# A change to a kernel

A Trainium2 kernel in raw Bass. Each change is traced through the code before it is run; then its result is given, and at the end why.

## The inputs

From the reference program:

~~~python
kernel_name = 'mk_gnn_preln_d2_gnn_r16_4a58ac'
~~~

The reference program's inputs, by name, type and shape:

~~~text
x: float32 [5000, 64]
src: int32 [165000]
dst: int32 [165000]
edge_attr_64: float32 [165000, 64]
edge_weight: float32 [165000]
L0_gnn_encW: float32 [64, 64]
L0_gnn_encb: float32 [64]
L0_gnn_eencW: float32 [64, 64]
L0_gnn_eencb: float32 [64]
L0_gnn_convW1: float32 [4, 64, 128]
L0_gnn_convb1: float32 [4, 128]
L0_gnn_convLnG: float32 [4, 128]
L0_gnn_convLnB: float32 [4, 128]
L0_gnn_convW2: float32 [4, 128, 64]
L0_gnn_convb2: float32 [4, 64]
L0_gnn_t: float32 [4]
L0_gnn_normG: float32 [4, 64]
L0_gnn_normB: float32 [4, 64]
L0_gnn_linW: float32 [64, 64]
L0_gnn_linb: float32 [64]
~~~

## The kernel

This version passes the check below. Parts that the changes do not touch are left out, as marked.

~~~python
from contextlib import ExitStack
import concourse.bass as bass
from concourse import mybir
F32 = mybir.dt.float32
BF16 = mybir.dt.bfloat16
I32 = mybir.dt.int32
ALU = mybir.AluOpType
ACT = mybir.ActivationFunctionType
AX_X = mybir.AxisListType.X
P = 128
N, D, E, L = 5000, 64, 165000, 4
D2 = 2 * D
NT = N // 125
NPAD = P * NT
K = 12
W = P * K
NW = 54
HALF = NW * W
EPAD = 2 * HALF
GT = 4
NG = K // GT
# ... lines 22 to 26 left out
CTILE = 108
# ... lines 28 to 39 left out
XT = 5
# ... lines 41 to 50 left out
def gnn(nc, x, src, dst, edge_attr, edge_weight, encW, encb, eencW, eencb, W1, b1, lnG, lnB, W2, b2,
# ... lines 52 to 64 left out
    with ExitStack() as whole:
        def sb(name, shape, dt=F32, ctx=whole):
            return ctx.enter_context(nc.sbuf_tensor(name, shape, dt))[tuple([slice(None)] * len(shape))]
# ... lines 68 to 93 left out
        zl = whole.enter_context(nc.psum_tensor("zl", [P, W], F32))[:, :]
        rx = whole.enter_context(nc.psum_tensor("rx", [P, W], F32))[:, :]
        turn = whole.enter_context(nc.psum_tensor("turn", [P, 1024], F32))[:, :]
        ps = [bank[:, i * 512:(i + 1) * 512] for bank, count in ((zl, 3), (rx, 3), (turn, 2)) for i in range(count)]
        with ExitStack() as c:
# ... lines 99 to 113 left out
            before = sb("before", [P, NT], F32, c)
            has = sb("has", [P, NT], F32, c)
            rows = sb("rows", [P, NT, CTILE], F32, c)
# ... lines 117 to 138 left out
            dst_f, pen_f, tlast_ps, bcnt_ok, bcnt_ps, tiles_ok, cnt_ok = (
                sem(f"has_{n}") for n in ("dstf", "penf", "tlastps", "bcnt", "bcntps", "tiles", "cnt"))
# ... lines 141 to 149 left out
            with nc.Block() as block:
                @block.sync
                def _(sp):
# ... lines 153 to 155 left out
                    sp.dma_start(dflat_i[P - 1:P, 0:FLAT_REAL], dst[real:E].unsqueeze(0)).then_inc(in_dst, 16)
# ... lines 157 to 169 left out
                    sp.dma_start(run_pen[EPAD:EPAD + 16].unsqueeze(0), pen_end[:, :]).then_inc(out_pen, 16)
                    sp.wait_ge(out_pen, 32)
                    sp.dma_start(cpen_b[:, :], run_pen[HALF:HALF + 1].unsqueeze(0)).then_inc(in_cpen, 16)
# ... lines 173 to 179 left out
                    sp.dma_start(before[0:1, 1:NT], cnt_tab[0:NT - 1].unsqueeze(0)).then_inc(in_cnt, 16)
# ... lines 181 to 184 left out
                def _(g):
# ... lines 186 to 200 left out
                    g.dma_start(dprev[0:1, 1:FLAT], dst_flat[0:FLAT - 1].unsqueeze(0)).then_inc(in_prev, 16)
# ... lines 202 to 209 left out
                    g.tensor_tensor(xn[:, :, :], xn[:, :, :], stats[:, 2, :].unsqueeze(2).broadcast_to(per_node),
                                    ALU.mult).then_inc(norm_g, 1)
# ... lines 212 to 216 left out
                def _(a):
# ... lines 218 to 220 left out
                    with nc.allow_non_contiguous_dma("columns of parameters, once"):
                        a.dma_start(attrB[0:D, :], eencb.unsqueeze(1)).then_inc(in_par, 16)
                        a.dma_start(attrB[D:D2, :], eencb.unsqueeze(1)).then_inc(in_par, 16)
# ... lines 224 to 226 left out
                    a.dma_start(W1s[D:D + 1, :, :], b1.unsqueeze(0)).then_inc(in_par, 16)
# ... lines 228 to 249 left out
                    for k in range(NC_CHUNK):
                        for half in range(2):
# ... lines 252 to 254 left out
                            a.activation(xnT[:, half, :], ps[4 + half][0:D, :], ACT.Relu).then_inc(xnT_sb, 1)
                    a.wait_ge(in_par, 16 * 17)
                @block.tensor
                def _(pe):
# ... lines 259 to 283 left out
                    pe.matmul(ps[0][:, 0:2], ones[:, :], b_cnt[:, :], start=True, stop=True).then_inc(bcnt_ps, 1)
                @block.vector
                def _(v):
# ... lines 287 to 299 left out
                    v.tensor_tensor(tdiag[:, :, :], ends.broadcast_to([P, CPART, P]),
                                    ident.unsqueeze(1).broadcast_to([P, CPART, P]), ALU.mult).then_inc(tdiag_ok, 1)
                    for i in range(3):
                        v.wait_ge(tlast_ps, i + 1)
                        v.tensor_copy(tlast_b[:, i * 512:(i + 1) * 512], ps[1 + i][:, :]).then_inc(tlast_sb, 1)
# ... lines 305 to 309 left out
                    for n in range(SIGNED[0]):
                        link(v.tensor_scalar(junk[:, :], tlast_b[:, :], node[:, n:n + 1], None, ALU.is_le, ALU.add,
                                             accum_out=cnt_t[:, n:n + 1]))
                        if n == 0:
                            v.wait_ge(in_x, 16)
                            link(v.tensor_reduce(stats[:, 0, :], h_cur[:, :, :], AX_X, ALU.add))
                            v.tensor_scalar(stats[:, 0, :], stats[:, 0, :], 1.0 / D, None, ALU.mult).then_inc(norm_v, 1)
# ... lines 317 to 336 left out
                    v.tensor_scalar(pen[:, :], junk[:, 0:FLAT], -0.5, 2.0 * BIG, ALU.add, ALU.mult).then_inc(pen_f, 1)
                    v.wait_ge(pen_f, 1)
                    for k in range(NC_CHUNK):
                        v.wait_ge(enc_ps, k + 1)
                        v.tensor_tensor(h_cur[:, k * CT:(k + 1) * CT, :], ps[6].rearrange("p (t d) -> p t d", d=D),
                                        encbs.unsqueeze(1).broadcast_to([P, CT, D]), ALU.add).then_inc(enc_sb, 1)
# ... lines 343 to 362 left out
                    v.scalar_tensor_tensor(out=cnt_r[:, :], in0=cnt_t[:, :], scalar=float(CTILE), in1=cnt_r[:, :],
                                           op0=ALU.mult, op1=ALU.add).then_inc(cnt_ok, 1)
# ... lines 365 to 373 left out
                    link(v.scalar_tensor_tensor(out=cnt_t[:, :], in0=cnt_r[:, :], scalar=-1.0 - ZROW, in1=has[:, :],
                                                op0=ALU.add, op1=ALU.mult))
                    link(v.tensor_scalar(cnt_t[:, :], cnt_t[:, :], float(ZROW), None, ALU.add))
                    link(v.tensor_copy(last_idx[:, :], cnt_t[:, :]))
        with ExitStack() as c:
            xg = [sb(f"xg{i}", [P, K, 2, D], F32, c) for i in range(2)]
            ea = [sb(f"ea{i}", [P, 2, K, D], F32, c) for i in range(2)]
            at = sb("at", [P, NG, GC], F32, c)
# ... lines 382 to 429 left out
            xg_in = [[sem(f"xg_in{i}_{gr}") for gr in range(NG)] for i in range(2)]
# ... lines 431 to 445 left out
            BU = 2 * NG
            Z0, U0, L0, M0, S0, BP0, BS0, A0, D0 = 2 * NG, NG, 2, 2, 2, 2 * BU, BU + 1, 2, 1
            PAIRS = NW // 2
            with nc.Block() as block:
                @block.sync
                def _(sp):
# ... lines 452 to 454 left out
                    def load(g, w, b, parts=P):
                        sp.wait_ge(z_ps, NG * g + NG - NG * 2 + Z0)
# ... lines 457 to 485 left out
                    for n, (dest, lst) in enumerate(((src_flat, src_n), (src_tile, src_t), (wgt_tile, wgt_n), (lo_tile, lo_t),
                                                     (hi_tile, hi_t))):
                        sp.dma_start(dest.rearrange(tiled, i=W), lst[:, :]).then_inc(out_lists, 16)
                    with sp.Fori(0, L) as l:
                        with sp.Fori(0, PAIRS - 2) as i:
# ... lines 491 to 501 left out
                        for b in range(2):
                            sp.wait_ge(st_out[b], 32 * PAIRS * (l + 1) + 32)
# ... lines 504 to 518 left out
                    for b in range(2):
                        sp.wait_ge(idx_in[b], 32 * (PAIRS * L + 1))
                        sp.wait_ge(ea_in[b], 32 * (PAIRS * L + 1))
                        sp.wait_ge(rp_in[b], 32 * (PAIRS * L + 1))
                @block.gpsimd
                def _(g_):
                    def window(g, i, l, b):
                        g_.wait_ge(idx_in[b], 32 * (l * PAIRS + i + 1))
                        g_.sem_inc(gather_go, 1)
                        for k in range(K):
                            if k % GT == 0:
                                g_.wait_ge(z_ps, NG * g + k // GT + 1 - NG * 2 + Z0)
                                g_.sem_inc(gather_go, 1)
                            for h in range(2):
                                g_.indirect_dma_start(xg[b][:, k, h, :], None, h_tab[:, :], bass.IndirectOffsetOnAxis(
                                    ap=idx[b][:, h, k:k + 1], axis=0)).then_inc(xg_in[b][k // GT], 16)
                    with g_.Fori(0, L) as l:
                        g_.wait_ge(tab_out, 16 * MC * l + 16)
                        g_.sem_inc(gather_go, 1)
                        with g_.Fori(0, PAIRS) as i:
                            for b in range(2):
                                window(l * NW + 2 * i + b, i, l, b)
                        for b in range(2):
                            g_.wait_ge(st_out[b], 32 * PAIRS * (l + 1) + 32)
# ... lines 543 to 547 left out
                def _(pe):
                    pe.sem_inc(z_ps, Z0)
                    pe.sem_inc(back_ps, BP0)
                    def forward(g, i, l, b):
                        pe.wait_ge(ea_in[b], 32 * (l * PAIRS + i + 1))
                        for gr in range(NG):
                            pe.wait_ge(at_sb, NG * g + gr + 1 - 2 + A0)
                            if gr == 0:
                                pe.wait_ge(back_sb, BU * (g - 1) + BS0)
                            for j in range(GT):
                                for h in range(2):
                                    ins = pe.matmul(ps[6 + (b + gr) % 2][h * D:(h + 1) * D, j * P:(j + 1) * P],
                                                    ea[b][:, h, gr * GT + j, :], ident[:, :], start=True, stop=True)
                            ins.then_inc(at_ps, 1)
                        pe.wait_ge(diff_ok, g + D0)
                        for gr in range(NG):
                            pe.wait_ge(at_sb, NG * g + gr + 1 + A0)
                            pe.matmul(ps[gr][:, :], attrW[:, :], at[:, gr, :], start=True, stop=True)
                            pe.wait_ge(xg_in[b][gr], 32 * GT * (l * PAIRS + i + 1))
                            for j in range(GT):
                                ins = pe.matmul(ps[gr][:, j * P:(j + 1) * P],
                                                xg[b][:, gr * GT + j, :, :].rearrange("p h d -> p (h d)"), ident[:, :],
                                                start=False, stop=True, skip_group_check=True)
                            ins.then_inc(z_ps, 1)
                    def back(g, b):
                        for r in range(BU):
                            gr, s_ = r % NG, r // NG
                            if r == 0:
                                pe.wait_ge(den_ok, g + 1)
                            if r == NG:
# ... lines 578 to 580 left out
                            for j in range(GT):
                                ins = pe.transpose(ps[6 + (b + r) % 2][:, j * P:(j + 1) * P], sum_v[:, gr * GT + j, :],
                                                   ident[:, :])
                            ins.then_inc(back_ps, 1)
                    with pe.Fori(0, L) as l:
                        g0 = l * NW
                        forward(g0, 0, l, 0)
                        with pe.Fori(0, PAIRS - 1) as i:
# ... lines 589 to 592 left out
                        forward(g0 + NW - 1, PAIRS - 1, l, 1)
# ... lines 594 to 597 left out
                        for j in range(4):
                            ins = pe.matmul(ps[3][0:1, j * P:(j + 1) * P], carry[:, j:j + 1], ident[:, :],
                                            start=True, stop=True)
                        ins.then_inc(prow_ps, 1)
                        pe.wait_ge(u_ok, NG * (g0 + NW) + U0)
                        pe.wait_ge(patched, 32 * (l + 1))
                        base = MC * l
                        for k in range(MC + 1):
                            if k < MC:
                                pe.wait_ge(hin_ok, base + k + 1)
                                for j in range(MT):
                                    dest = ps[0][0:D, j * P:(j + 1) * P]
# ... lines 610 to 612 left out
                            if k:
                                pe.wait_ge(y_ok, base + k)
                                for j in range(MT):
                                    ins = pe.transpose(ps[3][:, j * P:(j + 1) * P], y[:, j, :], ident[:, :])
                                ins.then_inc(yT_ps, 1)
                            if k < MC:
                                pe.wait_ge(hinT_sb, base + k + 1)
                                for j in range(MT):
                                    ins = pe.matmul(ps[6 + k % 2][:, j * P:(j + 1) * P],
                                                    hinT[:, j * P:(j + 1) * P], W1c[:, :], start=True, stop=True)
                                ins.then_inc(y_ps, 1)
                            if k:
# ... lines 625 to 627 left out
                                for j in range(MT):
                                    ins = pe.matmul(ps[2][:, j * D:(j + 1) * D], zT[:, j * P:(j + 1) * P], W2c[:, :],
# ... lines 630 to 632 left out
                def _(a):
                    a.wait_ge(pads_ok, 2)
                    whole_rows = ROWS_REAL * W
                    for dest, lst in ((src_i, src), (wgt_n, edge_weight)):
                        for r0, r1 in ((0, 96), (96, ROWS_REAL)):
                            a.dma_start(dest[r0:r1, :], lst[r0 * W:r1 * W].rearrange("(r i) -> r i", i=W)).then_inc(in_lists, 16)
                        a.dma_start(dest[ROWS_REAL:ROWS, 0:E - whole_rows], lst[whole_rows:E].unsqueeze(0)).then_inc(in_lists, 16)
# ... lines 640 to 645 left out
                    def logits(g, i, l, b):
                        for gr in range(NG):
                            a.wait_ge(z_ps, NG * (g - 1) + gr + 1 + Z0)
                            a.wait_ge(at_ps, NG * g + gr + 1)
                            a.activation(at[:, gr, :], ps[6 + (b + gr) % 2][:, :], ACT.Copy).then_inc(at_sb, 1)
                        a.wait_ge(sums_ok, g + 1 - 2 + S0)
                        a.wait_ge(rp_in[b], 32 * (l * PAIRS + i + 1))
                        a.activation(keep[b][:, :], rp[b][:, 0:W], ACT.Relu, scale=1.0 / BIG)
                        for gr in range(NG):
                            a.wait_ge(z_ps, NG * g + gr + 1 + Z0)
                            a.activation(u[b].rearrange("c (p k) -> c k p", k=K)[:, gr * GT:(gr + 1) * GT, :],
                                         ps[gr].rearrange("c (k p) -> c k p", p=P), ACT.Relu, bias=attrB[:, 0:1]
                                         ).then_inc(u_ok, 1)
                        a.wait_ge(u_ok, NG * (g + 1) + U0)
                        a.activation(zl[:, :], u[b][:, :], ACT.Identity, bias=tcur[:, 1:2], scale=tcur[:, 0:1]
                                     ).then_inc(l_ok, 1)
                    def empty(g, i, l, b):
                        a.wait_ge(st_out[b], 32 * (l * PAIRS + i) + 32)
                        for r in range(BU):
                            gr, s_ = r % NG, r // NG
                            a.wait_ge(back_ps, BU * g + r + 1 + BP0)
                            a.activation(st[b].rearrange("p h k c -> p k h c")[:, gr * GT:(gr + 1) * GT, :,
                                                                               s_ * D:(s_ + 1) * D],
                                         ps[6 + (b + r) % 2].rearrange("p (k h c) -> p k h c", k=GT, h=2), ACT.Copy
# ... lines 670 to 674 left out
                    with a.Fori(0, L) as l:
# ... lines 676 to 679 left out
                        with a.Fori(0, PAIRS - 1) as i:
# ... lines 681 to 686 left out
                        logits(g0 + NW - 1, PAIRS - 1, l, 1)
                        empty(g0 + NW - 2, PAIRS - 1, l, 0)
                        exponentials(g0 + NW - 1)
                        empty(g0 + NW - 1, PAIRS - 1, l, 1)
# ... lines 691 to 693 left out
                        for k in range(MC + 3):
                            if k < MC:
                                a.wait_ge(hinT_ps, base + k + 1)
                                a.activation(hinT[0:D, :], ps[0][0:D, :], ACT.Copy).then_inc(hinT_sb, 1)
                            if 0 < k <= MC:
# ... lines 699 to 701 left out
                                a.activation(zT[:, :], ps[3][:, :], ACT.Relu, scale=lncur[:, 0:1], bias=lncur[:, 1:2]
                                             ).then_inc(zT_sb, 1)
                            if k < MC:
                                a.wait_ge(y_ps, base + k + 1)
                                for j in range(MT):
                                    ins = a.activation(sqjunk[:, j, :], ps[6 + k % 2][:, j * P:(j + 1) * P], ACT.Square,
# ... lines 708 to 726 left out
                def _(v):
# ... lines 728 to 732 left out
                    def window(g, w, i, l, b):
                        link = Chain(v, dve_step, g * STEPS)
                        v.wait_ge(l_ok, g + 1 + L0)
                        link(v.tensor_tensor_scan(rx[:, :], rp[b][:, 0:W], zl[:, :], carry[:, 0:1], ALU.min, ALU.max))
                        v.tensor_tensor_scan(segmax[:, ::-1], rp[b][:, 1:W + 1][:, ::-1], rx[:, ::-1], -BIG,
                                             ALU.min, ALU.max).then_inc(max_ok, 1)
                        v.wait_ge(max_ok, g + 1 + M0)
                        v.tensor_scalar(step[:, :], segmax[:, 0:1], carry[:, 0:1], 0.0, ALU.subtract, ALU.max)
                        v.tensor_copy(wmax[:, bass.ds(w, 1)], segmax[:, 0:1])
                        v.tensor_tensor(rx[:, :], segmax[:, :], zl[:, :], ALU.subtract).then_inc(diff_ok, 1)
                        v.wait_ge(diff_ok, g + 1 + D0)
                        link(v.tensor_copy(carry[:, 0:1], segmax[:, W - 1:W]))
                        v.wait_ge(ex_ok, g + 1)
                        link(v.tensor_scalar(start2[:, :], carry[:, 1:3], step[:, :], None, ALU.mult))
                        v.wait_ge(back_ps, BU * (g - 1) + BP0)
                        v.tensor_tensor_scan(den[b][:, :], keep[b][:, :], rx[:, :], start2[:, 0:1],
                                             ALU.mult, ALU.add).then_inc(den_ok, 1)
                        link(v.scalar_tensor_tensor(out=rx[:, :], in0=u[b][:, :], scalar=EPS, in1=rx[:, :],
                                                    op0=ALU.add, op1=ALU.mult))
                        v.tensor_tensor_scan(num[b][:, :], keep[b][:, :], rx[:, :], start2[:, 1:2],
                                             ALU.mult, ALU.add).then_inc(sums_ok, 1)
                        v.wait_ge(sums_ok, g + 1 + S0)
                        link(v.tensor_copy(carry[:, 1:2], den[b][:, W - 1:W]))
                        link(v.tensor_copy(carry[:, 2:3], num[b][:, W - 1:W]))
# ... lines 757 to 761 left out
                    for n, (mat, parts, width) in enumerate(((W1s, D + 1, D2), (W2s, D2, D), (b2s, P, D))):
                        mean = wmean[0:parts, n, :]
                        link(v.tensor_reduce(mean, mat[:, :, :], AX_X, ALU.add))
                        link(v.tensor_scalar(mean, mean, 1.0 / width, None, ALU.mult))
                        link(v.tensor_tensor(mat[:, :, :], mat[:, :, :], mean.unsqueeze(2).broadcast_to([parts, L, width]),
# ... lines 767 to 777 left out
                    link(v.tensor_scalar(lo_t[:, :], src_t[:, :], 1.0 / NT, 0.5 / NT - 0.5, ALU.mult, ALU.add))
# ... lines 779 to 781 left out
                    link(v.scalar_tensor_tensor(out=hi_t[:, :], in0=lo_t[:, :], scalar=-float(NT), in1=src_t[:, :],
                                                op0=ALU.mult, op1=ALU.add))
                    for test, bound, shift in ((ALU.is_lt, 0.0, 1.0), (ALU.is_ge, float(NT), -1.0)):
                        link(v.tensor_scalar(off_t[:, :], hi_t[:, :], bound, shift, test, ALU.mult))
                        v.tensor_tensor(lo_t[:, :], lo_t[:, :], off_t[:, :], ALU.subtract)
                        ins = v.scalar_tensor_tensor(out=hi_t[:, :], in0=off_t[:, :], scalar=float(NT), in1=hi_t[:, :],
                                                     op0=ALU.mult, op1=ALU.add)
# ... lines 789 to 793 left out
                    with v.Fori(0, L) as l:
# ... lines 795 to 804 left out
                        v.tensor_tensor(x_acc[:, :, :], x_acc[:, :, :], b2s[:, bass.ds(l, 1), :].broadcast_to([P, NT, D]),
                                        ALU.add)
                        link(v.tensor_copy(tcur[:, 0:1], ts[:, bass.ds(l, 1)]))
                        v.tensor_scalar(tcur[:, 1:2], tcur[:, 0:1], EPS, None, ALU.mult).then_inc(tcur_ok, 1)
                        with v.Fori(0, PAIRS) as i:
                            for b in range(2):
                                window(l * NW + 2 * i + b, 2 * i + b, i, l, b)
                        v.wait_ge(dve_step, (l + 1) * NW * STEPS)
                        v.tensor_tensor_reduce(wjunk[:, :], wmax[:, :], win_hot[:, :], 1.0, 0.0, ALU.mult, ALU.add,
                                               carry[:, 3:4]).then_inc(carry_ok, 1)
                        v.wait_ge(prow_ps, l + 1)
                        link(v.tensor_copy(prow.rearrange("p a d -> p (a d)"), ps[3][0:1, :]))
# ... lines 817 to 823 left out
                        v.tensor_tensor(ptmp[:, :, :], prow[:, 1:3, 0:D], pdiff[:, 0:1, :].broadcast_to(both), ALU.mult)
                        link(v.tensor_tensor(pnew[:, :, :], pold[:, :, :], pdiff[:, 1:2, :].broadcast_to(both), ALU.mult))
                        link(v.tensor_tensor(pnew[:, :, :], pnew[:, :, :], ptmp[:, :, :], ALU.add))
                        link(v.reciprocal(pagg[:, :, :], pair[:, :, 0, :]))
                        link(v.tensor_tensor(pagg[:, :, :], pair[:, :, 1, :], pagg[:, :, :], ALU.mult))
# ... lines 829 to 831 left out
                        for k in range(MC + 3):
                            if k < MC:
# ... lines 834 to 839 left out
                                v.tensor_tensor(agg, dn[:, cs, D:D2], agg, ALU.mult).then_inc(hin_ok, 1)
                            if 1 < k < MC + 2:
                                cs = slice((k - 2) * MT, (k - 1) * MT)
                                v.wait_ge(o_ps, base + k - 1)
                                v.tensor_tensor(x_acc[:, cs, :], x_acc[:, cs, :], ps[2][:, 0:MT * D].rearrange("p (t d) -> p t d", d=D),
                                                ALU.add).then_inc(x_ok, 1)
                            if 0 < k <= MC:
# ... lines 847 to 850 left out
                                v.tensor_tensor(y[:, :, :], ps[6 + (k - 1) % 2].rearrange("p (t d) -> p t d", d=D2),
                                                yinv.unsqueeze(2).broadcast_to([P, MT, D2]), ALU.mult).then_inc(y_ok, 1)
                            if k > 2:
# ... lines 854 to 856 left out
                                for j in range(MT):
                                    t_ = (k - 3) * MT + j
                                    ins = v.scalar_tensor_tensor(out=h_cur[:, t_, :], in0=x_acc[:, t_, :],
                                                                 scalar=xinv[:, j:j + 1], in1=ncur[:, 0, :],
                                                                 op0=ALU.mult, op1=ALU.mult)
                                link(ins)
                                v.tensor_tensor(h_cur[:, cs, :], h_cur[:, cs, :],
                                                ncur[:, 1:2, :].broadcast_to([P, MT, D]), ALU.add).then_inc(ha_ok, 1)
                        assert link.n == PER_LAYER, link.n
        with ExitStack() as c:
            TW = 2 * K
            TB = 8
            NB = NG
            ST = TW - XT
            SIZES = [min(TB, ST - TB * q) for q in range(NB)]
            hd = [sb(f"hd{i}", [P, 2, K, D], F32, c) for i in range(2)]
            hs = [sb(f"hs{i}", [P, W], F32, c) for i in range(2)]
            rp = [sb(f"run{i}", [P, W], BF16, c) for i in range(2)]
            keep = [sb(f"kept{i}", [P, W], BF16, c) for i in range(2)]
            gh = [sb(f"gh{i}", [P, ST, D], F32, c) for i in range(2)]
            vm = [sb(f"vm{i}", [P, ST, D], F32, c) for i in range(2)]
            srcB = [sb(f"srcB{i}", [P, 2, W], F32, c) for i in range(2)]
            lists = [sb(f"lists{i}", [P, 4, 2, K], F32, c) for i in range(2)]
            sf, wl, lol, hil = ([lists[i][:, n, :, :] for i in range(2)] for n in range(4))
            flat = sb("flat", [P, K, 2], F32, c)
            dup = sb("dup", [P, TW], F32, c)
            move = sb("move", [P, ST], F32, c)
            tgt = [sb(f"tgt{i}", [P, ST], I32, c) for i in range(2)]
            eqw = sb("eqw", [P, NB, TB, P], F32, c)
            tri = sb("tri", [P, P], F32, c)
# ... lines 887 to 894 stand in the diff
            hT = sb("hT", [D, 2, MT * P], F32, c)
            squares = sb("squares", [P, MT, D], BF16, c)
            froot = sb("froot", [P, 2, MT], F32, c)
            fmean = sb("fmean", [P, MT], F32, c)
            finv = sb("finv", [P, MT], F32, c)
            xin = sb("xin", [P, NT, D], F32, c)
            tabs = [x_acc, h_cur]
            fx_in, fclr, ftri, ftrash, fT_ps, fT_sb, fo_ps, fo_ok, f_step, fh_ok, h2_out, hb_in = (
# ... lines 903 to 905 left out
            hd_in, ls_in, run_in = ([sem(f"{n}{i}") for i in range(2)] for n in ("hd_in", "ls_in", "run_in"))
            added = [sem(f"added{i}") for i in range(ACCS)]
            heads_out, hdT_ps, kept_ok, scan_ok, gh_ps, gh_sb = (
                sem(n) for n in ("heads_out", "hdT_ps", "kept_ok", "scan_ok", "gh_ps", "gh_sb"))
            eq_ok, merged_ps, v_sb, tgt_ok, m_step, scat_go, landed = (
                sem(n) for n in ("eq_ok", "merged_ps", "v_sb", "tgt_ok", "m_step", "scat_go", "landed"))
            z_ok, zsum_ps = sem("z_ok"), sem("zsum_ps")
            tab_in, tab_sum, out_ok = [sem("tab_in0"), sem("tab_in1")], sem("tab_sum"), sem("out_ok")
# ... lines 914 to 920 stand in the diff
                @block.sync
                def _(sp):
                    split = sp.value_load(patch_i[0:1, 1:2], min_val=0, max_val=N - 1)
                    heads = run_head[0:EPAD, :].rearrange("(h w j p) d -> h w p j d", h=2, w=NW, p=P)
                    def load_heads(w, b):
                        sp.wait_ge(hdT_ps, NG * w - NG + HP0)
                        for h in range(2):
                            sp.dma_start(hd[b][:, h, :, :], heads[h, w]).then_inc(hd_in[b], 16)
                    def load_lists(w, b):
                        sp.wait_ge(scan_ok, NG * w - NG + SC0)
# ... lines 931 to 937 stand in the diff
                            for dest, lst in ((sf, src_tile), (wl, wgt_tile), (lol, lo_tile), (hil, hi_tile)):
                                sp.dma_start(dest[b][:, h, :], lst[piece].rearrange("(p k) -> p k", k=K)).then_inc(ls_in[b], 16)
                            sp.dma_start(srcB[b][:, h, :], src_flat[bass.ds(h * HALF + w * W, W)]
                                         .partition_broadcast(P)).then_inc(ls_in[b], 16)
                    sp.wait_ge(fclr, 1)
                    sp.dma_start(xin[0:N // NT, :, :].rearrange("p t d -> p (t d)"),
                                 x.rearrange("(p t) d -> p (t d)", t=NT)).then_inc(fx_in, 16)
                    for b in range(2):
# ... lines 946 to 950 left out
                    with nc.allow_non_contiguous_dma("one row, as a column"):
                        sp.dma_start(hs[1][D:D2, W - 1:W], h_tab[bass.ds(split, 1), :].rearrange("a d -> d a")
# ... lines 953 to 956 left out
                    with sp.Fori(1, PAIRS) as i:
# ... lines 958 to 960 left out
                    for i, a in enumerate(acc):
# ... lines 962 to 971 left out
                def _(g_):
                    g_.sem_inc(landed, 1)
# ... lines 974 to 983 left out
                    def scatter(w, b, first=False):
                        g_.wait_ge(v_sb, NB * (w + 1) + V0)
                        g_.sem_inc(scat_go, 1)
                        g_.wait_ge(tgt_ok, w + 1 + T0)
                        g_.sem_inc(scat_go, 1)
                        for t_ in range(ST):
                            i, r = t_ % ACCS, t_ // ACCS
                            if not first or r:
                                g_.wait_ge(added[i], 16 * (WRITES[i] * w + r))
                                g_.sem_inc(landed if t_ == ACCS - 1 else scat_go, 1)
                            elif t_ == ACCS - 1:
                                g_.sem_inc(landed, 1)
# ... lines 996 to 999 left out
                    with g_.Fori(1, PAIRS) as i:
# ... lines 1001 to 1004 left out
                def _(pe):
# ... lines 1006 to 1008 left out
                    pe.sem_inc(zsum_ps, ZS0)
                    for k in range(MC):
# ... lines 1011 to 1013 left out
                        for j in range(MT):
                            ins = pe.transpose(ps[s_][0:D, j * P:(j + 1) * P], h_cur[:, k * MT + j, :], ident[:, :])
# ... lines 1016 to 1019 left out
                        for j in range(MT):
                            ins = pe.matmul(ps[2 + s_][:, j * D:(j + 1) * D], hT[:, s_, j * P:(j + 1) * P], linWs[:, :],
# ... lines 1022 to 1024 left out
                    for bank in node_sums:
                        pe.matmul(bank[:, 0:ZCOLS], ones[:, :], zeros[:, :], start=True, stop=True)
                        pe.matmul(bank[:, ZCOLS:512], ones[:, :], zeros[:, 0:512 - ZCOLS], start=False, stop=True,
                                  skip_group_check=True)
                    def heads_of(w, i, b, g):
                        if g == 0:
                            pe.wait_ge(hd_in[b], 32 * (i + 1))
                        pe.wait_ge(scan_ok, NG * w + g + SC0)
                        for j in range(GT):
                            for h in range(2):
                                ins = pe.matmul(heads_bank[h * D:(h + 1) * D, j * P:(j + 1) * P],
# ... lines 1036 to 1077 stand in the diff
                def _(a):
                    a.sem_inc(v_sb, V0)
                    a.sem_inc(gh_sb, GS0)
                    for k in range(MC + 1):
                        if k < MC:
                            a.wait_ge(fT_ps, k + 1)
                            if k > 1:
                                a.wait_ge(fo_ps, k - 1)
                            a.activation(hT[:, k % 2, :], ps[k % 2][0:D, :], ACT.Copy).then_inc(fT_sb, 1)
# ... lines 1087 to 1094 left out
                            a.activation(root, root, ACT.Sqrt, scale=1.0 / D, bias=ln_eps[:, 0:1]).then_inc(froot_ok, 1)
                    def masks(w, i, b):
                        a.wait_ge(scan_ok, NG * w - NG + SC0)
                        a.wait_ge(run_in[b], 32 * (i + 1))
                        a.activation(keep[b][:, :], rp[b][:, :], ACT.Relu, scale=1.0 / BIG).then_inc(kept_ok, 1)
                    def rows(w, b):
                        for q in range(NB):
                            a.wait_ge(gh_ps, NG * w + q + 1 + GP0)
                            if q == 0:
# ... lines 1104 to 1124 stand in the diff
                    v.sem_inc(scan_ok, SC0)
                    v.sem_inc(z_ok, Z0)
                    v.memset(xin[:, :, :], 0.0).then_inc(fclr, 1)
                    v.memset(tri[:, :], 1.0).then_inc(fclr, 1)
                    link = Chain(v, f_step)
                    link(v.memset(hs[1][0:D, W - 1:W], 0.0))
                    v.wait_ge(ftrash, 2)
                    link(v.tensor_copy(trash[:, :], trash_i[:, :]))
                    link(v.tensor_copy(row[:, :], row_i[:, :]))
                    v.wait_ge(fx_in, 16)
                    v.tensor_tensor(xin[:, :, :], xin[:, :, :], linbs.unsqueeze(1).broadcast_to([P, NT, D]), ALU.add
                                    ).then_inc(lin_ok, 1)
                    v.wait_ge(lin_ok, 1)
                    for k in range(MC + 1):
                        if k:
                            v.wait_ge(fc_ok, k)
                        if k < MC:
                            cs = slice(k * MT, (k + 1) * MT)
                            v.wait_ge(fo_ps, k + 1)
                            v.tensor_tensor(xin[:, cs, :], xin[:, cs, :],
                                            ps[2 + k % 2][:, 0:MT * D].rearrange("p (t d) -> p t d", d=D), ALU.add
# ... lines 1146 to 1148 left out
                            link(v.tensor_scalar(fmean[:, :], fmean[:, :], 1.0 / D, None, ALU.mult))
                            v.tensor_tensor(h_cur[:, cs, :], xin[:, cs, :], fmean.unsqueeze(2).broadcast_to([P, MT, D]),
                                            ALU.subtract).then_inc(fc_ok, 1)
                        if k:
# ... lines 1153 to 1155 left out
                            link(v.tensor_tensor(h_cur[:, cs, :], h_cur[:, cs, :],
                                                 finv.unsqueeze(2).broadcast_to([P, MT, D]), ALU.mult))
                            v.tensor_scalar(h_cur[:, cs, :], h_cur[:, cs, :], 0.0, None, ALU.max).then_inc(fh_ok, 1)
                    v.wait_ge(ftri, 1)
                    MS = NB + 5
                    def spread(w, b, g):
                        if g == 0:
                            v.wait_ge(kept_ok, w + 1)
                            v.wait_ge(gh_ps, NG * (w - 1) + GP0)
                        v.wait_ge(hdT_ps, NG * w + g + 1 + HP0)
                        cs = slice(g * GC, (g + 1) * GC)
                        v.tensor_tensor_scan(hs[b][:, cs], keep[b][:, cs], heads_bank[:, :],
                                             hs[b][:, g * GC - 1:g * GC] if g else hs[1 - b][:, W - 1:W],
                                             ALU.mult, ALU.add).then_inc(scan_ok, 1)
                        v.wait_ge(scan_ok, NG * w + g + 1 + SC0)
                    def compare(w, i, b, q, link):
                        if q == 0:
                            v.wait_ge(ls_in[b], 160 * (i + 1))
                        v.wait_ge(merged_ps, NB * (w - 1) + q + 1 + MP0)
                        tiles = [(n, (q * TB + n) // 2, (q * TB + n) % 2) for n in range(SIZES[q])]
                        for n, j, h in tiles:
                            ins = v.tensor_scalar(eqw[:, q, n, :], srcB[b][:, h, j * P:(j + 1) * P], sf[b][:, h, j:j + 1],
                                                  wl[b][:, h, j:j + 1], ALU.is_equal, ALU.mult)
                        ins.then_inc(eq_ok, 1)
                        for n, j, h in tiles:
                            t_ = q * TB + n
                            ins = v.scalar_tensor_tensor(out=djunk[:, n, :], in0=srcB[b][:, h, j * P:(j + 1) * P],
                                                         scalar=sf[b][:, h, j:j + 1], in1=tri[:, :],
                                                         op0=ALU.is_equal, op1=ALU.mult, accum_out=dup[:, t_:t_ + 1])
                        link(ins)
                    def targets(w, b, link):
                        v.wait_ge(landed, w + 1)
                        srcs = flat.rearrange("p k h -> p (k h)")[:, 0:ST]
                        v.tensor_copy(flat[:, :, :], sf[b].rearrange("p h k -> p k h"))
                        link(v.tensor_scalar(dup[:, 0:ST], dup[:, 0:ST], 1.0, None, ALU.min))
                        link(v.tensor_scalar(move[:, :], srcs, -1.0, trash[:, 0:1], ALU.mult, ALU.add))
# ... lines 1192 to 1229 stand in the diff
                    v.tensor_tensor(xin[:, 24:NT, :], xin[:, 24:NT, :],
                                    rx[:, 0:1024].rearrange("p (t d) -> p t d", d=D), ALU.add).then_inc(lin_ok, 1)
                    v.wait_ge(lin_ok, 2)
                    for i in range(ACCS):
                        v.wait_ge(tab_in[i % 2], 16 * (i // 2 + 1))
                        v.tensor_tensor(xin[:, :, :], xin[:, :, :], tabs[i % 2][:, :, :], ALU.add).then_inc(tab_sum, 1)
                        v.wait_ge(tab_sum, i + 1)
_INS = ['x', 'src', 'dst', 'edge_attr_64', 'edge_weight', 'L0_gnn_encW', 'L0_gnn_encb', 'L0_gnn_eencW', 'L0_gnn_eencb',
# ... lines 1238 to 1240 left out
def kernel(**inputs):
# ... lines 1242 to 1251 left out
    for i, (shape, dtype) in enumerate(_OUTS):
# ... lines 1253 to 1258 left out
~~~

## The check

Each version is built for the chip and then run in the instruction-level simulator with its race detector on. The run must end, and the outputs must be finite and agree with the reference within bounds. A version can fail by a data race, a semaphore race, a deadlock, NaN or inf, wrong values, a read of memory that it has not written, or a refusal by the build. The simulator fills memory that was never written with NaN and refuses most reads of bytes that still belong to an earlier tile.

## Change 1, to the kernel above

~~~diff
--- before.py
+++ after.py
@@ -887,8 +887,8 @@
             djunk = sb("djunk", [P, TB, P], F32, c)
             row_i = sb("row_i", [P, P], I32, c)
             row = sb("row", [P, P], F32, c)
-            lo_hot = sb("lo_hot", [P, XT, P], F32, c)
-            hi_hot = sb("hi_hot", [P, XT, NT], F32, c)
+            lo_hot = [sb(f"lo_hot{i}", [P, XT, P], F32, c) for i in range(2)]
+            hi_hot = [sb(f"hi_hot{i}", [P, XT, NT], F32, c) for i in range(2)]
             spreadz = [sb(f"spreadz{i}", [P, NT, D], F32, c) for i in range(2)]
             trash_i = sb("trash_i", [P, 1], I32, c)
             trash = sb("trash", [P, 1], F32, c)
@@ -914,7 +914,7 @@
             MP0, V0, T0, HP0, SC0, GP0, GS0 = NB, NB, 2, 2 * NG, 2 * NG, NG, NG
             Z0, ZS0 = 2 * XT, 2 * XT
             node_sums = [ps[i] for i in range(5)]
-            heads_bank, rows_bank, merge_bank = ps[5], ps[6], ps[7]
+            heads_bank, rows_bank, merge_bank = ps[5], (ps[6], ps[7], ps[6]), ps[7]
             WRITES = [len(range(i, ST, ACCS)) for i in range(ACCS)]
             PAIRS = NW // 2
             with nc.Block() as block:
@@ -931,7 +931,7 @@
                         for h in range(2):
                             sp.dma_start(rp[b][h * D:(h + 1) * D, :], run_pen[bass.ds(h * HALF + w * W, W)]
                                          .partition_broadcast(D)).then_inc(run_in[b], 16)
-                        sp.wait_ge(z_ok, XT * w - XT + Z0)
+                        sp.wait_ge(tgt_ok, w + 1)
                         sp.sem_inc(load_go, 1)
                         for h in range(2):
                             piece = bass.ds(h * HALF + w * W, W)
@@ -1036,42 +1036,62 @@
                                                 hd[b][:, h, g * GT + j, :], ident[:, :], start=True, stop=True)
                         ins.then_inc(hdT_ps, 1)
                     def rows_of(w, b, g):
+                        pe.wait_ge(scan_ok, NG * w + g + 1 + SC0)
                         if g == 0:
-                            pe.wait_ge(scan_ok, NG * (w + 1) + SC0)
                             pe.wait_ge(z_ok, XT * w + Z0)
-                        pe.wait_ge(gh_sb, NG * w + g + GS0)
+                            pe.wait_ge(gh_sb, NG * w + GS0)
+                        if g == 1:
+                            pe.wait_ge(v_sb, NB * w + V0)
+                        if g == 2:
+                            pe.wait_ge(gh_sb, NG * w + 1 + GS0)
                         for j in range(GT):
-                            ins = pe.transpose(rows_bank[:, j * P:(j + 1) * P], hs[b][:, (g * GT + j) * P:(g * GT + j + 1) * P],
+                            ins = pe.transpose(rows_bank[g][:, j * P:(j + 1) * P], hs[b][:, (g * GT + j) * P:(g * GT + j + 1) * P],
                                                ident[:, :])
                         ins.then_inc(gh_ps, 1)
                     def merge(w, b, q):
-                        pe.wait_ge(gh_sb, NG * w + q + 1 + GS0)
                         pe.wait_ge(eq_ok, NB * w + q + 1)
-                        pe.wait_ge(v_sb, NB * w + q + V0)
+                        if q == 0:
+                            pe.wait_ge(gh_sb, NG * w + 2 + GS0)
+                        else:
+                            pe.wait_ge(gh_sb, NG * w + q + 1 + GS0)
+                            pe.wait_ge(v_sb, NB * w + q + V0)
                         for j in range(SIZES[q]):
                             ins = pe.matmul(merge_bank[:, j * D:(j + 1) * D], eqw[:, q, j, :], gh[b][:, q * TB + j, :],
                                             start=True, stop=True)
                         ins.then_inc(merged_ps, 1)
-                    def add_up(w, b):
-                        for n in range(XT):
-                            pe.wait_ge(z_ok, XT * w + n + 1 + Z0)
-                            z = spreadz[(XT * b + n) % 2].rearrange("p t d -> p (t d)")
-                            for part, bank in enumerate(node_sums):
-                                ins = pe.matmul(bank[:, :], lo_hot[:, n, :], z[:, part * 512:(part + 1) * 512],
-                                                start=False, stop=True, skip_group_check=True)
-                            ins.then_inc(zsum_ps, 1)
+                    def add_up(w, b, n):
+                        pe.wait_ge(z_ok, XT * w + n + 1 + Z0)
+                        z = spreadz[(XT * b + n) % 2].rearrange("p t d -> p (t d)")
+                        for part, bank in enumerate(node_sums):
+                            ins = pe.matmul(bank[:, :], lo_hot[b][:, n, :], z[:, part * 512:(part + 1) * 512],
+                                            start=False, stop=True, skip_group_check=True)
+                        ins.then_inc(zsum_ps, 1)
                     def window(w, b, nxt):
-                        for g in range(NG):
-                            rows_of(w, b, g)
-                            if nxt is not None:
-                                heads_of(w + 1, nxt, 1 - b, g)
-                            merge(w, b, g)
-                        add_up(w, b)
+                        for n in range(XT - 1):
+                            add_up(w, b, n)
+                            if n < 2 and nxt is not None:
+                                heads_of(w + 1, nxt, 1 - b, n + 1)
+                            if n > 0 and n <= NB:
+                                merge(w, b, n - 1)
+                        for q in range(XT - 2, NB):
+                            merge(w, b, q)
+                        if nxt is None:
+                            add_up(w, b, XT - 1)
+                            return
+                        rows_of(w + 1, 1 - b, 0)
+                        rows_of(w + 1, 1 - b, 1)
+                        add_up(w, b, XT - 1)
+                        rows_of(w + 1, 1 - b, 2)
                     for g in range(NG):
                         heads_of(0, 0, 0, g)
+                    for g in range(NG):
+                        rows_of(0, 0, g)
+                    heads_of(1, 0, 1, 0)
                     with pe.Fori(0, PAIRS - 1) as i:
                         window(2 * i, 0, i)
+                        heads_of(2 * i + 2, i + 1, 0, 0)
                         window(2 * i + 1, 1, i + 1)
+                        heads_of(2 * i + 3, i + 1, 1, 0)
                     window(NW - 2, 0, PAIRS - 1)
                     window(NW - 1, 1, None)
                 @block.scalar
@@ -1104,21 +1124,27 @@
                                 a.wait_ge(merged_ps, NB * (w - 1) + MP0)
                             cols = SIZES[q] * D
                             a.activation(gh[b].rearrange("p t d -> p (t d)")[:, q * 512:q * 512 + cols],
-                                         rows_bank[:, 0:cols], ACT.Copy).then_inc(gh_sb, 1)
-                            if q == 0:
-                                a.wait_ge(landed, w + 1)
+                                         rows_bank[q][:, 0:cols], ACT.Copy).then_inc(gh_sb, 1)
+                    def merged(w, b):
+                        a.wait_ge(landed, w + 1)
+                        for q in range(NB):
+                            cols = SIZES[q] * D
                             a.wait_ge(merged_ps, NB * w + q + 1 + MP0)
                             a.activation(vm[b].rearrange("p t d -> p (t d)")[:, q * 512:q * 512 + cols],
                                          merge_bank[:, 0:cols], ACT.Copy).then_inc(v_sb, 1)
                     masks(0, 0, 0)
+                    masks(1, 0, 1)
+                    rows(0, 0)
                     with a.Fori(0, PAIRS - 1) as i:
-                        masks(2 * i + 1, i, 1)
-                        rows(2 * i, 0)
+                        merged(2 * i, 0)
                         masks(2 * i + 2, i + 1, 0)
                         rows(2 * i + 1, 1)
-                    masks(NW - 1, PAIRS - 1, 1)
-                    rows(NW - 2, 0)
+                        merged(2 * i + 1, 1)
+                        masks(2 * i + 3, i + 1, 1)
+                        rows(2 * i + 2, 0)
+                    merged(NW - 2, 0)
                     rows(NW - 1, 1)
+                    merged(NW - 1, 1)
                 @block.vector
                 def _(v):
                     v.sem_inc(tgt_ok, T0)
@@ -1192,38 +1218,42 @@
                         link(v.tensor_tensor(move[:, :], move[:, :], dup[:, 0:ST], ALU.mult))
                         link(v.tensor_tensor(move[:, :], move[:, :], srcs, ALU.add))
                         v.tensor_copy(tgt[b][:, :], move[:, :]).then_inc(tgt_ok, 1)
-                    def spread_out(w, b, link):
-                        v.wait_ge(zsum_ps, XT * w + ZS0)
-                        tiles = [(n, (ST + n) // 2, (ST + n) % 2) for n in range(XT)]
-                        for n, j, h in tiles:
-                            v.tensor_scalar(lo_hot[:, n, :], row[:, :], lol[b][:, h, j:j + 1], None, ALU.is_equal)
-                            ins = v.tensor_scalar(hi_hot[:, n, :], row[:, 0:NT], hil[b][:, h, j:j + 1],
+                    TILES_PE = [(n, (ST + n) // 2, (ST + n) % 2) for n in range(XT)]
+                    def hots(w, i, b, link):
+                        v.wait_ge(ls_in[b], 160 * (i + 1))
+                        v.wait_ge(zsum_ps, XT * w - XT + ZS0)
+                        for n, j, h in TILES_PE:
+                            v.tensor_scalar(lo_hot[b][:, n, :], row[:, :], lol[b][:, h, j:j + 1], None, ALU.is_equal)
+                            ins = v.tensor_scalar(hi_hot[b][:, n, :], row[:, 0:NT], hil[b][:, h, j:j + 1],
                                                   wl[b][:, h, j:j + 1], ALU.is_equal, ALU.mult)
                         link(ins)
-                        v.wait_ge(gh_sb, NG * (w + 1) + GS0)
-                        for n, j, h in tiles:
-                            v.wait_ge(zsum_ps, XT * w + n - 1 + ZS0)
-                            at_ = (ST + n) % TB * D
-                            v.tensor_tensor(spreadz[(XT * b + n) % 2][:, :, :],
-                                            rows_bank[:, at_:at_ + D].unsqueeze(1).broadcast_to([P, NT, D]),
-                                            hi_hot[:, n, :].unsqueeze(2).broadcast_to([P, NT, D]), ALU.mult).then_inc(z_ok, 1)
-                    def window(w, i, b, more=True):
+                    def spread_out(w, b, n):
+                        if n == 0:
+                            v.wait_ge(gh_sb, NG * (w + 1) + GS0)
+                        v.wait_ge(zsum_ps, XT * w + n - 1 + ZS0)
+                        at_ = (ST + n) % TB * D
+                        v.tensor_tensor(spreadz[(XT * b + n) % 2][:, :, :],
+                                        rows_bank[2][:, at_:at_ + D].unsqueeze(1).broadcast_to([P, NT, D]),
+                                        hi_hot[b][:, n, :].unsqueeze(2).broadcast_to([P, NT, D]), ALU.mult).then_inc(z_ok, 1)
+                    def window(w, i, b, nxt):
                         link = Chain(v, m_step, w * MS)
-                        for q in range(NB):
-                            compare(w, i, b, q, link)
-                            if more:
-                                spread(w + 1, 1 - b, q)
+                        hots(w, i, b, link)
+                        for n in range(XT):
+                            spread_out(w, b, n)
+                            if n < NG and nxt is not None:
+                                spread(w + 1, 1 - b, n)
+                            if 0 < n <= NB:
+                                compare(w, i, b, n - 1, link)
                         targets(w, b, link)
-                        spread_out(w, b, link)
                         assert link.n == MS, link.n
                     v.wait_ge(hb_in, 16)
                     for g in range(NG):
                         spread(0, 0, g)
                     with v.Fori(0, PAIRS - 1) as i:
-                        window(2 * i, i, 0)
-                        window(2 * i + 1, i, 1)
-                    window(NW - 2, PAIRS - 1, 0)
-                    window(NW - 1, PAIRS - 1, 1, more=False)
+                        window(2 * i, i, 0, i)
+                        window(2 * i + 1, i, 1, i + 1)
+                    window(NW - 2, PAIRS - 1, 0, PAIRS - 1)
+                    window(NW - 1, PAIRS - 1, 1, None)
                     v.wait_ge(zsum_ps, XT * NW + ZS0)
                     v.tensor_tensor(xin[:, 0:24, :], xin[:, 0:24, :], zl.rearrange("p (t d) -> p t d", d=D), ALU.add
                                     )
~~~

### Trace

1. The hunks in order.
 - `lo_hot`, `hi_hot` become pairs.
 - `rows_bank` becomes (ps6, ps7, ps6); `merge_bank` stays ps7.
 - The list load waits on `tgt_ok` instead of `z_ok`.
 - PE: new waits in `rows_of` and `merge`, per-tile `add_up`, reordered `window`, longer prologue.
 - ACT: `rows` is split into `rows` and `merged`, and the loop is reordered.
 - DVE: `hots` moves to the window start, `spread_out` is per tile, and `spread` and `compare` are interleaved.

2. Constants: NG=3, NB=3, XT=5, ST=19, SIZES=[8,8,3], NW=54, PAIRS=27. Below, "real" counts exclude the initial increments GS0=V0=MP0=3, HP0=SC0=6, Z0=ZS0=10, T0=2.

3. Space. Growth is 5·128·4 + 5·40·4 = 3360 bytes per partition. The visible buffers of this phase come to about 142 KB and x_acc plus h_cur add 20 KB, against about 208 KiB usable. The rest of `whole` is left out, so the total cannot be formed.

4. Bank ps6. Can `rows_of(w+1, ·, 0)` overwrite tiles still being read? It waits `z_ok` at XT(w+1)+Z0, so all five DVE products of w are finished. It also waits `gh_sb` at NG(w+1)+GS0, so ACT has copied q=2 of w. For g=2, `gh_sb, NG * w + 1 + GS0` means q=0 of the same window has left ps6. DVE reads ps6 only after `gh_sb` NG(w+1)+GS0, so ACT and DVE do not meet in that bank. Offsets (19+n)%8·64 = 192..448 are tiles 19..23, which g=2 wrote (tiles 16..23). The values match.

5. Bank ps7 is shared by rows g=1 and the merges. `rows_of` g=1 waits `v_sb` at NB·w+V0, so all merges of w-1 are copied out. `merge` q=0 waits `gh_sb, NG * w + 2 + GS0`, so ACT has copied q=1 from ps7. It dropped its `v_sb` wait, but the g=1 wait earlier on PE already passed the same value. q=1 and q=2 keep a `v_sb` wait on the preceding copy. The Trainium skill's PSUM page says two engines in one bank and quadrant collide even on disjoint columns; these waits order the whole bank.

6. `hs` and ps5. `rows_of` now waits `scan_ok` NG·w+g+1 and transposes only columns of group g, which that scan wrote. `spread(w+1)` overwrites hs[1-b], last transposed for w-1, after `gh_ps` NG·w+GP0, real 3w: satisfied by rows of w-1. `heads_of(w,g)` waits 3w+g scans, so the single ps5 bank is free. Index trips: i=0 gives heads 1 g1,g2; then 2 g0; 2 g1,g2; 3 g0. At i=25 the last call is window 53 g0 with hd_in index 26, matching 32·27. The tail `window(52, 0, 26)` finishes heads 53.

7. Lists. Is `tgt_ok` late enough for `load_lists(w)`? Waiting w+1 with T0=2 gives real w-1, so targets(w-2) is done. w=0 and w=1 pass on the initial 2; w=2 needs targets(0). Readers of lol, hil, wl, sf, srcB in w-2 are `hots`, `compare` and the flat copy. All come before the tgt copy on DVE, with linked waits after the last of each. `spread_out` reads none of them. The removed `z_ok` wait protected only reads that have moved to `hots`. `hots` itself waits `ls_in[b]` 160(i+1): two halves times five DMAs times 16.

8. The hot tables. `hots(w)` waits real zsum 5(w-1), so add_up of w-2, the last reader of lo_hot[b], has finished. Its last instruction is linked before `spread_out` reads hi_hot[b]. PE reaches lo_hot[b] only through `z_ok`. Tile G=5w+n of spreadz waits zsum real G-1, which is tile G-2, the same parity slot. A slot is never rewritten early.

9. Chain count: hots 1, compare 3, targets 4 (dup, and three on move) = 8 = MS. The assertion holds, and base w·MS stays correct.

10. Does PE against DVE close a cycle? PE: add 0, heads 1, add 1, heads 2, merge 0, add 2, merge 1, add 3, merge 2, rows 0, rows 1, add 4, rows 2, then heads(w+2,0). DVE: out 0, scan 0, out 1, scan 1, compare 0, out 2, scan 2, compare 1, out 3, compare 2, out 4, targets. heads 1 needs scan 0, whose heads(w+1,0) preceded the window. merge 0 needs compare 0, after scan 1. out 2 needs add 0; out 3 needs add 1; out 4 needs add 2, which needs out 2 and merge 0. compare q needs merge(w-1,q), earlier on PE. Every arrow points backwards.

11. ACT. Order is rows 0, then merged(w), masks(w+2), rows(w+1). rows 1 on PE needs merged(w); rows 2 needs gh q=0 of w+1, after masks(w+2). masks(w+2) needs 3(w+1) scans, finished in DVE window w-1, and run_in. The run load comes before the `tgt_ok` wait of its own `load_lists`. Assuming the SP loop alternates heads and lists (those lines are left out), it sits behind load_lists(w+1), which needs targets(w-1). scan(w+1,0) needs kept_ok w+2, given by masks(w+1) before rows(w). No cycle.

12. vm and scatter. `merged` waits `landed` w+1, reached when scatter(w-1) has passed ACCS-1, so earlier writes from the same buffer have landed. It needs targets(w-1), already issued by DVE. scatter(w) keeps its full v_sb and tgt_ok waits. gh[b] is rewritten only after merged_ps real 3(w-1), covering merge w-2.

13. Edges. Prologue: heads 0, rows 0 (v_sb, gh_sb and z_ok met by initial counts, g=2 by ACT's first copy), heads(1,0) after three scans. ACT tail: merged 52, rows 53, merged 53. PE tail: four adds with three merges, then add 4. DVE window 53 skips scans and still compares 0..2. The final wait zsum 5·54 is reached.

14. Operands. New copies and products read one PSUM input each; the fp32 transposes of 128×128 stay inside one bank. Accumulation in ps0..ps4 keeps start=False, and the start=True merges fall in ps7, so its bits are untouched.

15. Weighing. The riskiest access is rows g=1 in ps7 beside the merges, closed by `pe.wait_ge(v_sb, NB * w + V0)` and the q=0 wait on `gh_sb ... + 2`. Remaining doubt is the unseen SP order and the space total. The forecast is a pass.

Verdict before the run: it passes the check (chance of passing: 84 in 100).

### Result

The version passed the check. It also gave the right result on a Trainium2 chip.

## Why change 1 passed

A near version failed with a data race:

~~~text
RaceCondition: Single-core race (core 0)
WRITE(lists0) without proper synchronization with prior op READ(lists0) which is DVE instruction #3406, but this WRITE is only synchronized with DVE instructions through #3405. The current op is SDMA packets on HWDGE queue of SP (qSPDynamicHW) engines 0,1,2,3,4,5,6,7,8,9,10,11,12,13,14,15 (#2075 on engine 0).
Prior Instruction I-5403 : DVE TensorCopy wait:S[landed]>=R[DVE_tmp_5291] out=[dt.float32@flat_set:[[24, 128], [1, 24]]] in=[dt.float32@lists0_set:[[96, 128], [1, 12], [12, 2]]] 
[cut]
~~~

From that version to this one:

~~~diff
--- before.py
+++ after.py
@@ -932,5 +932,5 @@
                             sp.dma_start(rp[b][h * D:(h + 1) * D, :], run_pen[bass.ds(h * HALF + w * W, W)]
                                          .partition_broadcast(D)).then_inc(run_in[b], 16)
-                        sp.wait_ge(z_ok, XT * w - XT + Z0)
+                        sp.wait_ge(tgt_ok, w + 1)
                         sp.sem_inc(load_go, 1)
                         for h in range(2):
~~~

The easiest place to break is the reload of `sf[b]` for window w, which overwrites what window w-2 read from the same buffer. This version puts the `z_ok` products in `spread_out(w, b, n)` ahead of `targets`. `targets` still reads the list in `v.tensor_copy(flat[:, :, :], sf[b].rearrange("p h k -> p k h"))`.

`sp.wait_ge(tgt_ok, w + 1)` starts from T0=2, so it needs w-1 real increments. The last comes from the `tgt` copy of window w-2, which stands behind the flat copy and linked waits.

The near version kept `XT * w - XT + Z0`, or 5(w-1) real products. The fifth product of w-2 meets that, and it immediately precedes the flat copy. The message shows this: the write to `lists0` is ordered only through DVE #3405, while the DVE TensorCopy that waits on `landed` and reads `lists0` is #3406. That #3405 is the fifth product is likely; the message does not name it.

In the kernel before the change, `spread_out` followed `targets`, so the same `z_ok` count also covered the flat copy. The deciding rule comes from the code and the message: the semaphore that frees a buffer must be raised after its last reader. The list DMA is on the SP queue and the reader on DVE, so only a semaphore orders them.

The trace in hindsight. The forecast was right. Step 7 decided it: it counted w-1 real `tgt_ok` increments and placed the flat copy before the last of them.

One sentence of step 7 is false: "protected only reads that have moved to `hots`". Before the change, `z_ok` for w-2 rose after `compare` and `targets`, so it also protected their reads of `srcB`, `sf` and `wl`, the flat copy included. The near version raced on that copy.

Step 3 left the space total open, and the build settles it. Step 11 assumed the order of the left-out SP lines; the run ended, so that order does not deadlock. Step 15 ranked ps7 as riskiest; the near run points to `lists0`.

To carry over. When work that raises a buffer's release semaphore is moved earlier on its engine, list every read of that buffer left behind it, and check that the reload waits on a semaphore raised after the last one.
